# A change to a kernel

A Trainium2 kernel in raw Bass. Each change is traced through the code before it is run; then its result is given, and at the end why.

## The inputs

From the reference program:

~~~python
kernel_name = 'mk_seq_postln_d1_jaxref_r2_eff1e5'
_drawn_inputs = setup_inputs
def setup_inputs(seed: int=0):
    np.random.seed(seed)
    _w = jnp.asarray
    def _L0_attn_setup():
        import jax, jax.numpy as jnp
        import numpy as np
        import math
        NUM_RFS = 512
        DIM = 512
        OUT_DIM = 512
        B, S = (4, 1024)
        def _rfs(xw, ab, AB, gs):
            dot_products = jnp.einsum('...d,rd->...r', xw, ab[:, None] * gs)
            correction = (0.5 * jnp.sum(xw * xw, axis=-1))[..., None] * (ab * ab)
            return 1.0 / math.sqrt(NUM_RFS) * AB * jnp.exp(dot_products - correction)
        key = jax.random.key(seed)
        k1, k2, k3, k4 = jax.random.split(key, 4)
        x = jax.random.normal(k1, (B, S, DIM), dtype=jnp.float32) * 0.03
        input_weights = jax.random.normal(k2, (OUT_DIM, DIM), dtype=jnp.float32) * 0.03
        xis = jax.random.uniform(k3, (NUM_RFS,), dtype=jnp.float32) * 0.5
        proj_matrix = jax.random.normal(k4, (NUM_RFS, DIM), dtype=jnp.float32)
        return {'x': x, 'input_weights': input_weights, 'xis': xis, 'proj_matrix': proj_matrix}
    _L0_attn_in = _L0_attn_setup()
    def _L0_ffn_setup():
        import jax, jax.numpy as jnp
        import numpy as np
        INPUT_SIZE = 512
        OUTPUT_SIZE = 512
        key = jax.random.key(seed)
        kx, kt, kp, ktn, kpn = jax.random.split(key, 5)
        x = jax.random.normal(kx, (8, 1024, INPUT_SIZE), dtype=jnp.float32)
        theta = jax.random.normal(kt, (INPUT_SIZE, OUTPUT_SIZE), dtype=jnp.float32) * 0.02
        phi = jax.random.normal(kp, (INPUT_SIZE, OUTPUT_SIZE), dtype=jnp.float32) * 0.02
        theta_noise = jax.random.normal(ktn, (INPUT_SIZE, OUTPUT_SIZE), dtype=jnp.float32) * 0.01
        phi_noise = jax.random.normal(kpn, (INPUT_SIZE, OUTPUT_SIZE), dtype=jnp.float32) * 0.01
        return {'x': x, 'theta': theta, 'phi': phi, 'theta_noise': theta_noise, 'phi_noise': phi_noise}
    _L0_ffn_in = _L0_ffn_setup()
    _d = {'L0_attn_x': _L0_attn_in['x'], 'L0_attn_input_weights': _L0_attn_in['input_weights'], 'L0_attn_xis': _L0_attn_in['xis'], 'L0_attn_proj_matrix': _L0_attn_in['proj_matrix'], 'L0_ffn_theta': _L0_ffn_in['theta'], 'L0_ffn_phi': _L0_ffn_in['phi'], 'L0_ffn_theta_noise': _L0_ffn_in['theta_noise'], 'L0_ffn_phi_noise': _L0_ffn_in['phi_noise']}
    _x0 = _d['L0_attn_x']
    _d['L0_attn_x'] = jax.random.normal(jax.random.fold_in(jax.random.key(seed), 1), (4, 2048, 512), dtype=_x0.dtype)
    del _x0
    return _d
def setup_inputs(seed=0):
    import zlib
    import numpy as np
    out = dict(_drawn_inputs(seed))
    spreads = {}
    factors = {'L0_ffn_theta': 8.0, 'L0_ffn_theta_noise': 8.0}
    for name, (base, spread) in spreads.items():
        noise = np.random.default_rng([zlib.crc32(name.encode()), seed]).standard_normal(out[name].shape)
        drawn = base * np.exp(spread * noise) if base else spread * noise
        out[name] = jnp.asarray(drawn.astype(out[name].dtype))
    for name, factor in factors.items():
        out[name] = (out[name] * factor).astype(out[name].dtype)
    return out
~~~

## The kernel

This version passes the check below. Parts that the changes do not touch are left out, as marked.

~~~python
from contextlib import ExitStack
import numpy as np
import concourse.bass as bass
from concourse import mybir
P = 128
ALU = mybir.AluOpType
ACT = mybir.ActivationFunctionType
F32 = mybir.dt.float32
F32R = mybir.dt.float32r
EPS = 1e-5
TWO_PI_A = 6.28125
TWO_PI_B = float(np.float32(2 * np.pi - TWO_PI_A))
# ... lines 13 to 15 left out
def build(nc, xT, x, wT, xis, gsT, theta, phi, theta_noise, phi_noise, out):
    T, D = x.shape
    R = gsT.shape[1]
# ... lines 19 to 31 left out
    with ExitStack() as ctx:
# ... lines 33 to 38 left out
        sem = lambda name: ctx.enter_context(nc.semaphore(name))
# ... lines 40 to 97 left out
        mv = sb("mv", [P, C, 2])
# ... lines 99 to 147 left out
        neg_mean2_made, shift2_made, damp_made = sem("neg_mean2_made"), sem("shift2_made"), sem("damp_made")
# ... lines 149 to 155 left out
        mix_done, y_made, stats_made, mv_made = sem("mix_done"), sem("y_made"), sem("stats_made"), sem("mv_made")
# ... lines 157 to 303 left out
        def _(pool):
# ... lines 305 to 315 left out
                pool.tensor_tensor(turned(zT_lo, c), z[:, c, :], turned(zT_hi, c).bitcast(F32), ALU.subtract).then_inc(wT_lo_made, 1)
            def add_noise(buf, c, noise, loaded, n):
                pool.wait_ge(loaded[c], 16)
                pool.dma_start(buf[:, c, :], by_chunk(noise)[:, c, :], accum_op=ALU.add).then_inc(noise_added[n + c], 16)
            steps = 0
            def count_turns(angles, whole_turns, c, n, offset):
                nonlocal steps
                angle, turns = angles[:, c, :], whole_turns[:, c, :]
                pool.wait_ge(noise_added[n + c], 16)
                if offset:
                    pool.tensor_scalar(angle, angle, offset, 1.0, ALU.add, ALU.mult).then_inc(trig_step, 1)
                    steps += 1
                    pool.wait_ge(trig_step, steps)
                pool.tensor_scalar(turns, angle, 1.0 / (2 * np.pi), ROUNDER, ALU.mult, ALU.add).then_inc(trig_step, 1)
                steps += 1
                pool.wait_ge(trig_step, steps)
                if n:
                    pool.tensor_scalar(turns, turns, -ROUNDER, -TWO_PI_A, ALU.add, ALU.mult).then_inc(turns_made, 1)
                    return
                pool.tensor_scalar(turns, turns, -ROUNDER, -TWO_PI_A, ALU.add, ALU.mult).then_inc(trig_step, 1)
                steps += 1
                pool.wait_ge(trig_step, steps)
                pool.tensor_tensor(angle, angle, turns, ALU.add).then_inc(turns_made, 1)
            for c in range(C):
                add_noise(theta_angle, c, theta_noise, theta_loaded, 0)
            for c in range(C - 1):
                count_turns(theta_angle, theta_turns, c, 0, HALF_PI)
            for c in range(C):
                add_noise(phi_angle, c, phi_noise, phi_loaded, C)
            def root2(b, j):
                n = C * b + j + 1
                pool.wait_ge(mv2_made, n)
                pool.wait_ge(damp_made, 2 * (b + 1))
                pool.tensor_tensor(var_eps2[:, j:j + 1], mv2[:, j, 1:2], damp[:, j:j + 1], ALU.add).then_inc(var2_made, 1)
                pool.wait_ge(var2_made, n)
                pool.tensor_tensor(rstd2[:, j:j + 1], var_eps2[:, j:j + 1], neg_half[:, 0:1], ALU.pow).then_inc(rstd2_made, 1)
            def make_damp(b, var_made):
                pool.wait_ge(var_made, C * (b - 1) if var_made is mv_made else C * (b + 1))
                pool.tensor_tensor(damp[:, :], mv[:, :, 1], eps[:, :], ALU.add).then_inc(damp_made, 1)
                pool.wait_ge(damp_made, 2 * b + 1)
                pool.tensor_tensor(damp[:, :], damp[:, :], eps[:, :], ALU.mult).then_inc(damp_made, 1)
            def sum_chunks(k, raw):
                pool.wait_ge(sine_made, 4 * C)
                pool.tensor_tensor(chunk_sums[k], raw[:, 0:H, :], raw[:, H:C, :], ALU.add).then_inc(chunk_sums_made, 1)
                pool.wait_ge(chunk_sums_made, 2 * k + 1)
                pool.tensor_tensor(chunk_sums[k][:, 0, :], chunk_sums[k][:, 0, :], chunk_sums[k][:, 1, :],
                                   ALU.add).then_inc(chunk_sums_made, 1)
            def pair_sum(b, p):
                pool.wait_ge(square_done, 2 * C * b + C * p + C + SQUARE_CREDIT)
                pool.tensor_tensor(parts[:, p, :, 0, :], parts[:, p, :, 0, :], parts[:, p, :, 1, :], ALU.add).then_inc(sum_made, 2)
            def pair_residual2(b, p):
                pool.wait_ge(mag_made, C * b + 2 * p + 2)
                pool.tensor_tensor(parts[:, p, :, 0, :], z[:, 2 * p:2 * p + 2, :], parts[:, p, :, 0, :], ALU.add).then_inc(y2_made, 2)
            def pair_scale2(b, p):
                n = C * b + 2 * p + 2
                both = slice(2 * p, 2 * p + 2)
                pool.wait_ge(mv2_made, n)
                pool.wait_ge(damp_made, 2 * b + 2)
                pool.tensor_tensor(var_eps2[:, both], mv2[:, both, 1], damp[:, both], ALU.add).then_inc(var2_made, 2)
                pool.tensor_tensor(neg_mean2[:, both], mv2[:, both, 0], minus_one[:, :], ALU.mult).then_inc(neg_mean2_made, 2)
                pool.wait_ge(var2_made, n)
                pool.tensor_tensor(rstd2[:, both], var_eps2[:, both], neg_half[:, :], ALU.pow).then_inc(rstd2_made, 2)
                pool.wait_ge(rstd2_made, n)
                pool.wait_ge(neg_mean2_made, n - C)
                pool.tensor_tensor(shift2[:, both], neg_mean2[:, both], rstd2[:, both], ALU.mult).then_inc(shift2_made, 2)
            pool.wait_ge(exponent_set, 4)
            count_turns(theta_angle, theta_turns, 3, 0, HALF_PI)
            pool.wait_ge(squares_made, 2 * C)
            pool.wait_ge(xT_lo_made, C)
            for c in range(C):
                count_turns(phi_angle, phi_turns, c, C, 0.0)
            make_damp(0, first_var_made)
            sum_chunks(0, theta_turns)
            sum_chunks(1, phi_turns)
            for j in range(C):
                root2(0, j)
            make_damp(1, first_var_made)
            def step(b, behind_plain=False):
                if not behind_plain:
                    pair_sum(b - 1, 1)
# ... lines 396 to 402 stand in the diff
            b = NB - 1
            pair_scale2(b - 1, 0)
            pair_scale2(b - 1, 1)
            make_damp(b, mv_made)
            def residual_tile(n, j):
                pool.wait_ge(mag_made, C * b + n + 1)
                pool.tensor_tensor(parts[:, j // 2, j % 2, 0, :], last_z[:, j, :], parts[:, j // 2, j % 2, 0, :],
                                   ALU.add).then_inc(last_residual_made, 1)
            def scale_tile(n, j, mean_scale):
                one = slice(j, j + 1)
                pool.wait_ge(damp_made, 2 * b + 2)
                pool.tensor_tensor(var_eps2[:, one], mv2[:, j, 1:2], damp[:, one], ALU.add).then_inc(var2_made, 1)
                pool.tensor_tensor(neg_mean2[:, one], mv2[:, j, 0:1], mean_scale, ALU.mult).then_inc(neg_mean2_made, 1)
                pool.wait_ge(var2_made, C * b + n + 1)
                pool.tensor_tensor(rstd2[:, one], var_eps2[:, one], neg_half[:, 0:1], ALU.pow).then_inc(rstd2_made, 1)
                pool.wait_ge(rstd2_made, C * b + n + 1)
                pool.wait_ge(neg_mean2_made, C * (b - 1) + n + 1)
                pool.tensor_tensor(shift2[:, one], neg_mean2[:, one], rstd2[:, one], ALU.mult).then_inc(shift2_made, 1)
            residual_tile(0, 1)
            residual_tile(1, 0)
            for n, j in enumerate((1, 0, 3)):
                pool.wait_ge(mv2_made, C * b + n + 1)
                scale_tile(n, j, minus_one[:, 0:1])
        @block.scalar
        def _(act):
            act.sem_inc(square_done, SQUARE_CREDIT)
            for c in range(C):
                act.dma_start(z[:, c, :], by_chunk(wT)[:, c, :]).then_inc(wT_loaded[c], 16)
            def sum_square(q, j, slot, k):
                n = C * (q - NORMS_ON_PE) + j
                if not (isinstance(q, int) and n == 0):
                    act.wait_ge(sumsq_done, n)
                nc.scalar.activation(unused[:, :], x_tok[:, slot, j, :], ACT.Square,
                                     accum_out=norm_col[:, k, j:j + 1]).then_inc(sumsq_done, 1)
            def square_columns(q, c, src):
                nc.scalar.activation(squares[q][c], src[:, c, :], ACT.Square).then_inc(squares_made, 1)
            def copy_norms(q):
                act.wait_ge(norm_done, q + 1)
                nc.scalar.activation(norm_bc[:, q % 2, :], norm_ps[q][:, :], ACT.Copy).then_inc(norm_copied, 1)
            def round_total(n, made, count):
                act.wait_ge(made, count)
                nc.scalar.activation(total_hi[n], totals[n][:, 0, :], ACT.Copy).then_inc(total_hi_made, 1)
            def split_hi(b, raw):
                if b:
                    act.wait_ge(xT_loaded, 16 * b)
                for c in range(C):
                    if b == 0:
                        act.wait_ge(xT_first_loaded[c], 16)
                    if b == 0 and c == H:
                        round_total(0, squares_summed, 3)
                    nc.scalar.activation(xT_hi[:, c, :], raw[:, c, :], ACT.Copy).then_inc(xT_hi_made, 1)
            for c in range(C):
                act.wait_ge(gs_loaded[c], 16)
                nc.scalar.activation(gs_hi[:, c, :], gs_raw[:, c, :], ACT.Copy).then_inc(gs_hi_made, 1)
                act.wait_ge(wT_loaded[c], 16)
                if c:
                    nc.scalar.activation(turned(zT_hi, c), z[:, c, :], ACT.Copy).then_inc(wT_hi_made, 1)
                square_columns(0, c, z)
            act.wait_ge(xis_loaded, 16)
            nc.scalar.activation(AB[:, :], ab[:, :], ACT.Exp).then_inc(AB_made, 1)
            split_hi(0, xT_first)
            for c in range(C):
                square_columns(1, c, xT_first)
            copy_norms(0)
            def weights(j, n):
                k = n % 2
                act.wait_ge(expo_made, n + 1)
                nc.scalar.activation(W_raw[:, k, :], expo[:, k, :], ACT.Exp, scale=ab[:, j:j + 1]).then_inc(exp_done, 2)
                act.wait_ge(exp_done, 2 * (n + 1))
                act.wait_ge(W_scale_made, 1)
                nc.scalar.activation(W_hi[:, j, :], W_raw[:, k, :], ACT.Copy,
                                     scale=W_scale[:, j:j + 1]).then_inc(W_hi_made, 1)
            def features(n, j, k=None):
                exponents = F_raw[:, j, :] if k is None else expo[:, k, :]
                act.wait_ge(expo_made, n + 1)
                nc.scalar.activation(F_hi[:, j, :], exponents, ACT.Exp, scale=ab[:, j:j + 1]).then_inc(exp_done, 1)
                nc.scalar.activation(F_raw[:, j, :], exponents, ACT.Exp, scale=ab[:, j:j + 1]).then_inc(exp_done, 1)
            for n, (q, j) in enumerate(FIRST_EXPONENTS):
                if q == 0:
                    weights(j, n)
# ... lines 483 to 578 left out
            def second_step():
# ... lines 580 to 586 left out
                def second_variance(j):
# ... lines 588 to 590 left out
                    act.wait_ge(damp_made, 1)
# ... lines 592 to 1012 left out
        def _(dve):
# ... lines 1014 to 1142 left out
            def pair_stats2(b, p, i):
                dve.wait_ge(y2_made, C * b + 2 * p + 2)
                nc.vector.bn_stats(stats2[:, 2 * p + i, :], parts[:, p, i, 0, :]).then_inc(stats2_made, 1)
# ... lines 1146 to 1210 left out
            def second_step():
# ... lines 1212 to 1272 left out
                def split_sums(name):
                    k = QUARTER_SUMS.index(name)
                    both = slice(H * k, H * k + H)
                    dve.wait_ge(sums_hi_made, SUMS_ORDER.index(name) + 1)
                    lower(T_lo[:, both, :], plain_T_lo[:, both, :], T_hi[:, both, :]).then_inc(T_made, 1)
                split_sums("T1")
                pair_sum(b, 0)
                split_sums("T3")
                turn_norms(b + 3, 0)
                first_norm2(2)
                first_norm2(3)
                split_sums("T2")
                pair_residual2(b, 0)
                split_sums("T4")
                pair_sum(b, 1)
                split_columns(b + 2, 0)
            def pair_sum(b, p):
                dve.wait_ge(square_done, 2 * C * b + C * p + C + SQUARE_CREDIT)
                tt(parts[:, p, :, 0, :], parts[:, p, :, 0, :], parts[:, p, :, 1, :], ALU.add).then_inc(sum_made, 2)
            def pair_residual2(b, p):
                dve.wait_ge(mag_made, C * b + 2 * p + 2)
                tt(parts[:, p, :, 0, :], z[:, 2 * p:2 * p + 2, :], parts[:, p, :, 0, :], ALU.add).then_inc(y2_made, 2)
            def turn_squares(b, p, src=z, squares=turned_squares):
                both = slice(2 * p, 2 * p + 2)
                dve.wait_ge(y_made, C * b + 2 * p + 2)
                nc.vector.transpose(squares[p], src[:, both, :]).then_inc(squares_turned, 1)
            def landed_half_sums(b, p, raws=pair_raw):
                n = 8 * (b - PLAIN) + 4 * p
                raw = raws[p]
                A11, A12, A21, A22 = [raw[:, k * Q:(k + 1) * Q] for k in (0, 1, 6, 2)]
                S1, S2, S3, S4 = [raw[:, (3 + k) * Q:(4 + k) * Q] for k in range(4)]
                dve.wait_ge(halves_landed[p], 48 * (b - PLAIN + 1))
                tt(S1, A22, A21, ALU.add).then_inc(half_sums_made, 1)
                tt(S3, A11, A21, ALU.subtract).then_inc(half_sums_made, 1)
                dve.wait_ge(half_sums_made, n + 1)
                tt(S2, S1, A11, ALU.subtract).then_inc(half_sums_made, 1)
                dve.wait_ge(half_sums_made, n + 3)
                tt(S4, A12, S2, ALU.subtract).then_inc(half_sums_made, 1)
            def split_halves(b, p, his=pair_hi, los=pair_lo, raws=pair_raw):
                dve.wait_ge(halves_hi_made, 2 * (b - PLAIN) + p + 1)
                dve.wait_ge(half_sums_made, 8 * (b - PLAIN) + 4 * p + 4)
                lower(los[p][:, 0:3 * Q], raws[p][:, 0:3 * Q], his[p][:, 0:3 * Q]).then_inc(halves_lo_made, 1)
            def split_half_sums(b, p, his=pair_hi, los=pair_lo, raws=pair_raw):
                dve.wait_ge(half_sums_hi_made, 2 * (b - PLAIN) + p + 1)
                lower(los[p][:, 3 * Q:7 * Q], raws[p][:, 3 * Q:7 * Q], his[p][:, 3 * Q:7 * Q]).then_inc(half_sums_lo_made, 1)
            def join_V(b, p, bank, place, **how):
                dve.wait_ge(U_copied, 2 * (b - PLAIN) + p + 1)
                dve.wait_ge(quarter_done, quarters_done(b, p, "M7", **how))
                tt(place[:, 1, 0, :], BANKS[bank]["M7"][:, :], place[:, 1, 0, :], ALU.add).then_inc(joined, 1)
            def join_C11(b, p, bank, place, **how):
                dve.wait_ge(first_copied, 2 * (b - PLAIN) + p + 1)
                dve.wait_ge(quarter_done, quarters_done(b, p, "M2", **how))
                tt(place[:, 0, 0, :], BANKS[bank]["M2"][:, :], place[:, 0, 0, :], ALU.add).then_inc(joined, 1)
            def join_C22(b, p, bank, place):
                dve.wait_ge(W_copied, 2 * (b - PLAIN) + p + 1)
                tt(place[:, 1, 1, :], BANKS[bank]["M7"][:, :], place[:, 1, 1, :], ALU.add).then_inc(joined, 1)
            def join_C21(b, p, bank, place, **how):
                dve.wait_ge(joined, joins_done(b, p, "V"))
                dve.wait_ge(quarter_done, quarters_done(b, p, "M4", **how))
                tt(place[:, 1, 0, :], BANKS[bank]["M4"][:, :], place[:, 1, 0, :], ALU.add).then_inc(joined, 1)
            def open_step(b, pair, slot, behind_plain=False):
                dve.wait_ge(x_loaded[slot], 16 * (pair + 1))
                if behind_plain:
                    dve.wait_ge(y2_made, C * (b - 1) + 2)
                    residual1(b, slot, 0)
                    pair_stats2(b - 1, 0, 0)
                    residual1(b, slot, 1)
                    turn_squares(b, 0)
                    split_columns(b + 1, 1)
                    pair_stats2(b - 1, 0, 1)
                    pair_stats2_made(b - 1, 0)
                    stats1(b, 0)
                    pair_moments2(0)
                    stats1_made(b, 0)
                    dve.wait_ge(damp_made, 2 * b - 1)
                    moments1(0)
                else:
                    pair_stats2(b - 1, 0, 1)
                    pair_stats2_made(b - 1, 0)
                    residual1(b, slot, 0)
# ... lines 1353 to 1358 stand in the diff
                pair_residual2(b - 1, 1)
                pair_stats2(b - 1, 1, 0)
                residual1(b, slot, 2)
                pair_stats2(b - 1, 1, 1)
                pair_stats2_made(b - 1, 1)
                stats1(b, 1)
                pair_moments2(1)
                stats1_made(b, 1)
                residual1(b, slot, 3)
                moments1(1)
                turn_squares(b, 1)
                stats1(b, 2)
                stats1_made(b, 2)
                stats1(b, 3)
                moments1(2)
                stats1_made(b, 3)
                dve.wait_ge(norms_loaded, 16 * (b + 2 - NORMS_ON_PE + 1))
                next_exponent(b, slot, 0, wide_project_ps)
                moments1(3)
                next_exponent(b, slot, 1, wide_project_ps)
                landed_half_sums(b, 0)
                split_halves(b, 0)
                next_exponent(b, slot, 2, wide_project_ps)
                split_half_sums(b, 0)
                next_exponent(b, slot, 3, wide_project_ps)
            def step(b, pair, slot, behind_plain=False):
                first, second = parts[:, 0], parts[:, 1]
                open_step(b, pair, slot, behind_plain)
                landed_half_sums(b, 1)
                split_halves(b, 1)
                split_feature_pair(C * (b + 2) + 1, 0)
                split_feature_pair(C * (b + 2) + 3, 1)
                split_half_sums(b, 1)
                join_V(b, 0, 0, first)
                join_C11(b, 0, 0, first)
                join_C22(b, 0, 0, first)
                join_C21(b, 0, 0, first)
                join_V(b, 1, 1, second)
                pair_sum(b, 0)
                join_C11(b, 1, 1, second)
# ... lines 1399 to 1407 stand in the diff
                open_step(e, NB // 2 - 1, 0)
                def sum_tile(p, i, squares):
                    dve.wait_ge(square_done, 2 * C * b + SQUARE_CREDIT + squares)
                    tile = halves_of(p, True)[:, i]
                    tt(tile[:, 0, :], tile[:, 0, :], tile[:, 1, :], ALU.add).then_inc(sum_made, 1)
                def residual_tile(p, i, n):
                    dve.wait_ge(mag_made, C * b + n + 3)
                    tile = halves_of(p, True)[:, i, 0, :]
                    tt(tile, last_z[:, 2 * p + i, :], tile, ALU.add).then_inc(y2_made, 1)
                def stats_tile(j, made, n):
                    dve.wait_ge(made, n)
                    nc.vector.bn_stats(stats2[:, j, :], halves_of(j // 2, True)[:, j % 2, 0, :]).then_inc(stats2_made, 1)
                def moments_tile(n, j):
                    dve.wait_ge(stats2_made, C * b + n + 1)
                    moments(j, stats2, mv2, mv2_made)
                split_feature_pair(C * (e + 2) + 1, 0)
                split_feature_pair(C * (e + 2) + 3, 1)
                landed_half_sums(e, 1)
                split_halves(e, 1)
                split_half_sums(e, 1)
                join_V(e, 0, 0, first, split=True)
                join_C11(e, 0, 0, first, split=True)
                join_C22(e, 0, 0, first)
                join_C21(e, 0, 0, first, split=True)
                dve.wait_ge(x_loaded[1], 16 * (NB // 2))
                residual1(b, 1, 0, last_z, wide_project_ps)
                stats1(b, 0, last_z)
                pair_sum(e, 0)
                residual1(b, 1, 1, last_z, wide_project_ps)
# ... lines 1437 to 1442 stand in the diff
                residual1(b, 1, 3, last_z, wide_project_ps)
                pair_moments2(0)
                turn_squares(b, 1, last_z, last_squares)
                stats1(b, 2, last_z)
                stats1(b, 3, last_z)
                for j in range(C):
                    stats1_made(b, j)
                    moments1(j)
                join_V(e, 1, 0, second, alone=True)
                join_C11(e, 1, 0, second, alone=True)
                landed_half_sums(b, 0, last_raw)
                split_halves(b, 0, last_hi, last_lo, last_raw)
                join_C22(e, 1, 0, second)
                split_half_sums(b, 0, last_hi, last_lo, last_raw)
                join_C21(e, 1, 0, second, alone=True)
                landed_half_sums(b, 1, last_raw)
                pair_sum(e, 1)
                split_halves(b, 1, last_hi, last_lo, last_raw)
                join_V(b, 0, 1, first, alone=True)
                split_half_sums(b, 1, last_hi, last_lo, last_raw)
                join_C11(b, 0, 1, first, alone=True)
                pair_residual2(e, 1)
                join_C22(b, 0, 1, first)
                join_C21(b, 0, 1, first, alone=True)
                pair_stats2(e, 1, 0)
                pair_stats2(e, 1, 1)
                pair_stats2_made(e, 1)
                sum_tile(0, 1, 4)
                pair_moments2(1)
                sum_tile(0, 0, 4)
                join_V(b, 1, 0, last_parts, alone=True)
                join_C11(b, 1, 0, last_parts, alone=True)
                stats_tile(1, last_residual_made, 1)
                moments_tile(0, 1)
                join_C22(b, 1, 0, last_parts)
                join_C21(b, 1, 0, last_parts, alone=True)
                stats_tile(0, last_residual_made, 2)
                moments_tile(1, 0)
                sum_tile(1, 1, 7)
                sum_tile(1, 0, 8)
                residual_tile(1, 1, 0)
                residual_tile(1, 0, 1)
                stats_tile(3, y2_made, C * b + 1)
                moments_tile(2, 3)
                stats_tile(2, y2_made, C * b + 2)
                moments_tile(3, 2)
                dve.wait_ge(last_deviation_made, 1)
                nc.vector.reciprocal(rstd2[:, 2:3], rstd2[:, 2:3]).then_inc(last_root_made, 1)
                normalise(1, 2, z[:, 0, :], last_parts[:, 0, 0, :], last_root_made, mv2, rstd2, last_out_made)
            first_step()
            second_step()
            for slot in range(2):
                step(PLAIN + slot, 1, slot, behind_plain=(slot == 0))
            with dve.Fori(2, NB // 2 - 1) as pair:
                for slot in range(2):
                    step(pair * 2 + slot, pair, slot)
            last_steps()
def kernel(**inputs):
    import concourse.bacc as _bacc
    from concourse.bass_utils import run_bass_kernel_spmd as _run
    x = np.asarray(inputs["L0_attn_x"])
    tokens = x.reshape(-1, x.shape[-1])
    w = np.asarray(inputs["L0_attn_input_weights"])
    gs = np.asarray(inputs["L0_attn_proj_matrix"])
    laid = {
        "xT": tokens.T, "x": tokens, "wT": w.T, "xis": inputs["L0_attn_xis"], "gsT": gs.T,
        "theta": inputs["L0_ffn_theta"], "phi": inputs["L0_ffn_phi"],
        "theta_noise": inputs["L0_ffn_theta_noise"], "phi_noise": inputs["L0_ffn_phi_noise"],
    }
    nc = _bacc.Bacc("TRN2", target_bir_lowering=False, num_devices=1)
    arrays, args = {}, []
    for name, a in laid.items():
        a = np.ascontiguousarray(a)
        arrays[f"in_{name}"] = a
        args.append(nc.dram_tensor(f"in_{name}", a.shape, mybir.dt.from_np(a.dtype), kind="ExternalInput").ap())
    args.append(nc.dram_tensor("out_tokens", tokens.shape, F32, kind="ExternalOutput").ap())
    build(nc, *args)
    r = _run(nc, [arrays], core_ids=[0])
    return r.results[0]["out_tokens"].reshape(x.shape)
~~~

## The check

Each version is built for the chip and then run in the instruction-level simulator with its race detector on. The run must end, and the outputs must be finite and agree with the reference within bounds. A version can fail by a data race, a semaphore race, a deadlock, NaN or inf, wrong values, a read of memory that it has not written, or a refusal by the build. The simulator fills memory that was never written with NaN and refuses most reads of bytes that still belong to an earlier tile.

## Change 1, to the kernel above

~~~diff
--- before.py
+++ after.py
@@ -396,7 +396,6 @@
                 pair_scale2(b - 1, 0)
                 pair_scale2(b - 1, 1)
                 make_damp(b, mv_made)
-                pair_residual2(b, 0)
             step(PLAIN, behind_plain=True)
             with pool.Fori(PLAIN + 1, NB - 1) as b:
                 step(b)
@@ -1353,6 +1352,7 @@
                     pair_moments2(0)
                     stats1(b, 0)
                     stats1_made(b, 0)
+                    dve.wait_ge(damp_made, 2 * b - 1)
                     residual1(b, slot, 1)
                     moments1(0)
                     turn_squares(b, 0)
@@ -1399,9 +1399,10 @@
                 turn_norms(b + 3, 1 - slot)
                 join_C22(b, 1, 1, second)
                 join_C21(b, 1, 1, second)
+                pair_residual2(b, 0)
                 split_columns(b + 2, 0)
+                pair_stats2(b, 0, 0)
                 split_columns(b + 2, 1)
-                pair_stats2(b, 0, 0)
             def last_steps():
                 e, b = NB - 2, NB - 1
                 first, second = parts[:, 0], parts[:, 1]
@@ -1437,6 +1438,7 @@
                 turn_squares(b, 0, last_z, last_squares)
                 stats1(b, 1, last_z)
                 residual1(b, 1, 2, last_z, wide_project_ps)
+                pair_residual2(e, 0)
                 pair_stats2(e, 0, 0)
                 pair_stats2(e, 0, 1)
                 pair_stats2_made(e, 0)
~~~

### Trace

1. Hunks in order.
 - Pool `step(b)` loses `pair_residual2(b, 0)`, with its wait on `mag_made` and its `y2_made` increment of 2.
 - The `else` branch of Vector `open_step` gains `dve.wait_ge(damp_made, 2 * b - 1)`.
 - Vector `step` gains `pair_residual2(b, 0)` after `join_C21(b, 1, 1, second)`, and `pair_stats2(b, 0, 0)` moves ahead of `split_columns(b + 2, 1)`.
 - `last_steps` gains `pair_residual2(e, 0)` before `pair_stats2(e, 0, 0)`.
 - Buffers: `parts[:, 0, :, 0, :]`, `z[:, 0:2, :]`, `stats2`, and indirectly `mv`.

2. Is every pair-0 residual made once? Pool ran b = PLAIN up to NB-2. Vector `step` runs PLAIN and PLAIN+1, then pairs 2 to NB//2-2. With PLAIN = 2, implied by `PLAIN + slot` followed by `pair * 2 + slot` from 4, that reaches NB-3. The new line in `last_steps` makes e = NB-2. `second_step` already holds its own call. Coverage is exact.

3. Do `y2_made` counts hold? For b = 2, with C = 4, pair 0 brings 8 to 10 and pair 1, in the next `open_step`, brings 10 to 12. `pair_stats2(b, 0, *)` waits for C*b+2 = 10. For e, `last_steps` runs pair 0 before the stats and pair 1 later. Every increment in these steps now comes from Vector in issue order, so the thresholds match.

4. Is the new operand pattern legal, and written first? The Vector helper is the one already called for pair 1; its operands are SBUF tiles with the same partitions. `mag_made >= C*b+2` guards `parts`. Pair sums come first: `pair_sum(b, 0)` stands before `join_C11(b, 1, 1, second)`, and `pair_sum(e, 0)` before `residual1(b, 1, 1, ...)`. The `z` values were read by `turn_squares` of the same step, so they are in place.

5. Can the earlier wait on `mag_made` deadlock? Vector formerly reached its `y2_made` wait after both column splits; it now waits before them. A cycle needs Scalar or TensorE to want the b+2 columns before making the magnitudes of b. Those queues are left out. `second_step` issues its residual before `split_columns(b + 2, 0)`, which suggests the order is tolerable. This stays unproven, but no printed line makes a cycle.

6. Which other order did the removed Pool instruction carry? Pool issued `make_damp(b, mv_made)` immediately before it. `make_damp` reads `mv[:, :, 1]`, increments `damp_made` to 2b+1, and then waits for that value. Hence the old `y2_made` value C*b+2 told Vector that Pool had finished reading `mv` of step b. Vector overwrites `mv` in `moments1` of step b+1. That guarantee left with the instruction.

7. Is it replaced in the loop? `open_step(b)` waits for `damp_made >= 2b-1`, which is the first increment of `make_damp(b-1)`, before `moments1(0)`. For b = 3 it waits for 5, and `make_damp(2)` gives 5. For b = e it waits for 2e-1, covering `make_damp(e-1)`. Pool reaches that call after `pair_scale2(b-2, 1)`, whose `mv2_made` came from the preceding `open_step`. The loop is ordered and has no circular wait here.

8. Is it replaced for the final tile, b = NB-1? Its `moments1(j)` calls stand in `last_steps`, not in `open_step`. They need `damp_made >= 2e+1`. The printed lines from `open_step(e)` to these calls hold no such wait. `pair_residual2(e, 0)` waits on `mag_made`; `pair_stats2` waits on `y2_made`, now raised by Vector; the rest are joins, `residual1`, `turn_squares` and `stats1`.

9. Could a later Pool action close it? After `make_damp(e)`, Pool's next work is `pair_scale2(e, 0)`, which waits for `mv2_made` of `pair_moments2(0)`. Between that call and `moments1(0)` Vector has only `turn_squares(b, 1, ...)`, two `stats1` and `stats1_made(b, 0)`. Earlier Pool signals, such as `shift2_made` for e-1, precede `make_damp(e)` and say nothing about it. The bodies of `moments1` and `pair_moments2` are left out, but the existing explicit damp wait in the `behind_plain` branch, where Vector also makes its own preceding residual, shows that they are not relied on for this order. The Trainium skill's overview says engines run in parallel and synchronise only through semaphores.

10. Weighing: the loop closes, the deadlock question has no printed cycle, and values follow the same arithmetic. The open fault is Pool's read of `mv` in `make_damp(NB-2)` against Vector's write in the final `moments1`. Pool will usually be early in time, but happens-before is missing. The forecast is a data race on `mv`, with an unseen wait as the main doubt.

Verdict before the run: it fails with a data race (chance of passing: 23 in 100).

### Result

The version failed with a data race.

~~~text
RaceCondition: Single-core race (core 0)
WRITE(mv) without proper synchronization with prior op READ(mv) which is Pool instruction #205, but this WRITE is only synchronized with Pool instructions through #204.
Prior Instruction I-631 :  PL TensorTensor wait:S[mv_made]>=R[Pool_tmp_600] out=[dt.float32@damp_set:[[4, 128], [1, 4]]] in=[dt.float32@mv_set+1:[[8, 128], [2, 4]], dt.float32@eps_set:[[4, 128], [1, 4]]] op=AluOpType.add  update:S[damp_made]++1
Current Instruction I-4040 : DVE BNStatsAggregate wait:S[stats_made]>=53 out=[dt.float32@mv_set:[[8, 128], [1, 2]]] in=[dt.float32@stats_set:[[24, 128], [1, 6]]]  update:S[mv_made]++1
~~~

## Trying a fix

Steps 8 and 9 found it. The message's READ, `mv_made` with a register threshold, is the loop's `make_damp(NB - 2)`. The WRITE, `BNStatsAggregate` behind `stats_made` 53, is the final `moments1(0)`. The final loop needs `damp_made` at `2 * e + 1`; the other `mv` writers already wait.

~~~diff
--- before.py
+++ after.py
@@ -1448,4 +1448,5 @@
                 stats1(b, 2, last_z)
                 stats1(b, 3, last_z)
+                dve.wait_ge(damp_made, 2 * e + 1)
                 for j in range(C):
                     stats1_made(b, j)
~~~

The first increment of `make_damp(e)` brings `damp_made` to `2 * e + 1` and fires after its read of `mv`, so all four final `moments1` calls follow it. Pool needs only `mv2_made` and `mv_made` from `open_step(e)`, already issued, so no cycle shows. Later increments come from Pool in order, so the wait itself does not race. The remaining doubt is a second order that the removed `y2_made` signal carried further on in `last_steps`, which the first stop may have hidden. Chance of passing: 87 in 100.

The patched version passed the check.

The run confirms that the missing order was the fault; the patched version was not run on a chip. The patch cures it: `2 * e + 1` is the increment of the read itself. It gives up only Vector's freedom to run ahead of that read. "Pool needs only `mv2_made` and `mv_made`" is false: `pair_sum(b - 1, 1)` also waits on `square_done`. The lines that raise that count step by step are left out, so "no cycle shows" rested partly on unprinted lines; the pass settles it for the simulator. "The other `mv` writers already wait" is partly a guess, since `second_step` is mostly left out.

## Why change 1 failed

The deciding rule is in the message, and the Trainium skill's overview agrees: engines synchronise only through semaphores. Before the change, the `y2_made` wait in `pair_stats2(e, 0, 0)` protected the final `moments1` calls, because Pool raised that count after its read. Vector's own increment does not prove that read by Pool. A chip could overwrite `mv` before Pool reads it.

The trace in hindsight. Steps 6, 8 and 9 decided it, and they hold in what decides. One sentence in step 8 is inexact: "the rest" also includes `split_feature_pair`, `landed_half_sums`, `split_halves`, `split_half_sums`, `pair_sum` and `pair_moments2`, but no printed body among them waits on `damp_made`, so its conclusion stands. Step 5 left a possible deadlock open, resting on left-out Scalar and TensorE lines; the patched version keeps the moved residual and passes, which settles that in the simulator. Step 9 inferred that the left-out body of `moments1` holds no such wait; the message confirms the unguarded write.

To carry over. When an instruction moves from one engine to another, list what its semaphore increment also proved about earlier instructions on the old engine, and check that every consumer that relied on that order, including the separately written last steps, still has it, through another chain of semaphores or a replacement wait.
